# A change to a kernel

A Trainium2 kernel in Tile for eight cores. Each change is traced through the code before it is run; then its result is given, and at the end why.

## The inputs

From the reference program:

~~~python
kernel_name = 'mk_conv_preact_d2_conv_nchw384_ee4bc8'
~~~

The reference program's inputs, by name, type and shape, before any split over the cores:

~~~text
x: bfloat16 [16, 384, 32, 32]
L0_conv_qkv_w: bfloat16 [1152, 384]
L0_conv_proj_w: bfloat16 [384, 384]
L0_conv_proj_b: bfloat16 [384]
L1_conv_Wf: bfloat16 [384, 384]
L1_conv_bf: bfloat16 [384]
L1_conv_Wv: bfloat16 [384, 384]
L1_conv_bv: bfloat16 [384]
L1_conv_Wp: bfloat16 [384, 384]
L1_conv_bp: bfloat16 [384]
L1_conv_sim_alpha: bfloat16 [1]
L1_conv_sim_beta: bfloat16 [1]
~~~

## The kernel

This version passes the check below. Parts that the changes do not touch are left out, as marked.

~~~python
import concourse.bass as bass
import concourse.tile as tile
from concourse import mybir
from concourse.libnrt import (
    PhysicalAddress,
    get_dma_mask_from_physical,
    logical_to_physical_core_id,
)
BF = mybir.dt.bfloat16
F32 = mybir.dt.float32
AF = mybir.ActivationFunctionType
AL = mybir.AluOpType
AX = mybir.AxisListType
ET = mybir.EngineType
CORES = 8
P = 128
C = 384
KT = 3
N = 1024
HN = 512
HD0 = 32
SCALE = HD0 ** -0.5
EPS_GN = 1e-5
EPS2 = 1e-24
ALL = [list(range(CORES))]
def input_shard_spec():
    return {"x": (("core_a", "core_b"), None, None, None)}
def _phys(arm, rank):
    return logical_to_physical_core_id(
        arm.logical - arm.logical % CORES + rank, arm.node_id_4, trn_type="TRN2"
    )
def _bc(ap, axis, n):
    a = ap.unsqueeze(axis)
    shape = list(a.shape)
    shape[axis] = n
    return a.to_broadcast(shape)
class K:
    pass
def kernel(tc, ins, outs):
    nc = tc.nc
    out = outs[0]
    from contextlib import ExitStack
    with ExitStack() as keep, ExitStack() as es:
        _body(tc, nc, ins, out, keep, es)
class Step:
    def __init__(self, fn, pe=0, dve=0, need=0, gap=0, due=None, cols=None):
        self.cols = int(pe * 1.9) if cols is None else cols
        self.fn, self.pe, self.dve, self.need, self.gap, self.due = fn, pe, dve, need, gap, due
class Banks:
    def __init__(self, pool):
        self.pool, self.ids, self.pos = pool, [7], 0
    def use(self, ids):
        self.ids, self.pos = list(ids), 0
    def swap(self, old):
        b = self.ids[self.pos % len(self.ids)]
        rest = [self.ids[(self.pos + 1 + i) % len(self.ids)] for i in range(len(self.ids) - 1)]
        self.use(rest + ([] if old is None else [old]))
        return b
    def _next(self, dtype):
        b = self.ids[self.pos % len(self.ids)]
        self.pos += 1
        w = HN if dtype == F32 else 2 * HN
        return self.pool.tile([P, w], dtype, name=f"b{b}_{w}", offset=b * 2048)
    def full(self, dtype=F32):
        return self._next(dtype)
    def small(self, dtype=F32):
        return self._next(dtype)
class SafeBanks(Banks):
    def __init__(self, pool):
        self.pool = pool
    def _next(self, dtype):
        w = HN if dtype == F32 else 2 * HN
        return self.pool.tile([P, w], dtype, name=f"safe_{w}")
def _body(tc, nc, ins, out, keep, es):
# ... lines 75 to 82 left out
    bk = Banks(psum)
# ... lines 84 to 86 left out
    V, A, G, T = nc.vector, nc.scalar, nc.gpsimd, nc.tensor
    g = G
    rounds = []
    for idx, kind in enumerate(("whole", "half", "half")):
        r = K()
        r.idx, r.half, r.safe = idx, kind == "half", False
        r.nch = 1 if r.half else 2
        rounds.append(r)
    last = rounds[-1]
    def load_x(r):
        r.x = x3.tile([P, KT, N], BF, name="x")
# ... lines 98 to 114 left out
    wq3 = [d2.tile([P, KT, HN], BF, name="xn1"), d2.tile([P, KT, HN], BF, name="xn1"),
           d2.tile([P, KT, HN], BF, name="f2")]
# ... lines 117 to 121 left out
    for nm, tag in zip(names, ("f", "f", "y", "y")):
        wn[nm] = d2.tile([P, KT, HN], BF, name=tag)
        nc.sync.dma_start(wn[nm][:, :, 0:C], ins[nm].rearrange("(t p) c -> p t c", p=P))
    def vec(nm, eng):
        b = cp.tile([P, KT], BF, name="b_" + nm)
        with nc.allow_non_contiguous_dma(reason="bias vectors"):
            nc.sync.dma_start(b[:], ins[nm].rearrange("(k p) -> p k", p=P))
        f = cp.tile([P, KT], F32, name="f_" + nm)
        eng.tensor_copy(f[:], b[:])
        return f
    ident = cp.tile([P, P], BF, name="ident")
    V.memset(ident[:], 1.0)
    g.affine_select(
        out=ident[:], in_=ident[:], compare_op=AL.is_equal, fill=0.0, base=0,
        pattern=[[-1, P]], channel_multiplier=1,
    )
    def band(t, pattern, base, mult, width, value):
        V.memset(t, value)
        g.affine_select(
            out=t, in_=t, compare_op=AL.is_ge, fill=0.0, base=base,
            pattern=pattern, channel_multiplier=mult,
        )
        g.affine_select(
            out=t, in_=t, compare_op=AL.is_ge, fill=0.0, base=width - 1 - base,
            pattern=[[-s, n] for s, n in pattern], channel_multiplier=-mult,
        )
    neghalf = cp.tile([P, 32], F32, name="neghalf")
    V.memset(neghalf[:], -0.5)
    ind = cp.tile([P, KT, 32], F32, name="ind")
    band(ind[:], [[P, KT], [-12, 32]], 0, 1, 12, 1.0 / 12.0)
    indT = cp.tile([32, C], F32, name="indT")
    band(indT[:], [[1, C]], 0, -12, 12, 1.0)
    wqkvT = cp.tile([P, KT, 9 * P], BF, name="wqkvT")
    wT = {nm: cp.tile([P, KT, C], BF, name="T_" + nm) for nm in wn}
    pjT, wfT, wvT, wpT = (wT[n] for n in names)
    def tr_w(jobs, act=False):
        ps = bk.full(BF)
        for b, (src, _) in enumerate(jobs):
            for k in range(KT):
                T.transpose(
                    ps[:, b * HN + k * P : b * HN + (k + 1) * P], src[:, k * P : (k + 1) * P], ident[:]
                )
        for b, (_, dst) in enumerate(jobs):
            (A.copy if act else V.tensor_copy)(
                dst, ps[:, b * HN : b * HN + C].rearrange("p (k c) -> p k c", k=KT)
            )
    def tr_qkv(ts, act):
        tr_w([(wq3[t // 3][:, t % 3, 0:C], wqkvT[:, :, t * P : (t + 1) * P]) for t in ts], act)
    def group_aggr(st, nchunk):
        mv = sp.tile([P, KT, 2], F32, name="mv")
        for k in range(KT):
            V.bn_aggr(mv[:, k, :], st[:, k, 0:nchunk, :].rearrange("p n s -> p (n s)"))
        sq = sp.tile([P, KT], F32, name="sq")
        V.tensor_tensor(sq[:], mv[:, :, 0], mv[:, :, 0], op=AL.mult)
        V.tensor_tensor(mv[:, :, 1], mv[:, :, 1], sq[:], op=AL.add)
        return mv
    def group_stats(mv):
        ps = bk.small()
        for k in range(KT):
            T.matmul(
                ps[0:32, 0:2], lhsT=ind[:, k, :], rhs=mv[:, k, :], start=k == 0, stop=k == KT - 1
            )
        gs = sp.tile([32, 2], F32, name="gs")
        V.tensor_copy(gs[:], ps[0:32, 0:2])
        return gs
    def group_rstd(gs, on_pool=True):
        sq = sp.tile([32, 1], F32, name="gsq")
        V.tensor_tensor(sq[:], gs[:, 0:1], gs[:, 0:1], op=AL.mult)
        gr = sp.tile([32, 2], F32, name="gr")
        V.tensor_copy(gr[:, 0:1], gs[:, 0:1])
        va = sp.tile([32, 1], F32, name="va")
        V.scalar_tensor_tensor(va[:], gs[:, 1:2], EPS_GN, sq[:], op0=AL.add, op1=AL.subtract)
        if on_pool:
            g.tensor_tensor(gr[:, 1:2], va[:], neghalf[0:32, 0:1], op=AL.pow)
            return gr
        I32 = mybir.dt.int32
        y = sp.tile([32, 1], F32, name="gy")
        a = sp.tile([32, 1], F32, name="ga")
# ... lines 200 to 210 left out
    def group_coeffs(gr):
        ps = bk.small()
        for k in range(KT):
            T.matmul(
                ps[:, 2 * k : 2 * k + 2], lhsT=indT[:, k * P : (k + 1) * P], rhs=gr[:],
                start=True, stop=True,
            )
        co = sp.tile([P, KT, 2], F32, name="co")
        V.tensor_copy(co[:], ps[:, 0 : 2 * KT].rearrange("p (k s) -> p k s", k=KT))
        return co
    def bn1(r, k, h):
        if k + h == 0:
            r.st = sp.tile([P, KT, 2, 6], F32, name="st")
        if True:
            V.bn_stats(r.st[:, k, h, :], r.x[:, k, h * HN : (h + 1) * HN])
    def gn1m(r):
        r.mv = group_aggr(r.st, 2)
    def gn1a(r):
        r.gs = group_stats(r.mv)
    def gn1b(r):
        r.gr = group_rstd(r.gs)
    def gn1c(r):
        r.co = group_coeffs(r.gr)
    def xn1(r, k, eng):
        if k == 0:
            r.xn = d2.tile([P, KT, N], BF, name="xn")
        eng.tensor_scalar(
            r.xn[:, k, :], r.x[:, k, :], r.co[:, k, 0:1], r.co[:, k, 1:2],
            op0=AL.subtract, op1=AL.mult,
        )
    def alloc_qkv(r):
        h = "h" if r.half else ""
        pl = d2 if r.half else l1
        r.q = pl.tile([P, KT, r.nch * HN], BF, name="q" + h)
        r.k = x3.tile([P, KT, N], BF, name="k")
        r.v = x3.tile([P, 8, 12, 33], BF, name="v")
        g.memset(r.v[:, :, :, 32:33], 1.0)
        r.on = [None] * r.nch
        r.o = [None] * r.nch
    def qk_proj(r, dst, wt, t, ch, act=False):
        ps = bk.full()
        for k in range(KT):
            T.matmul(
                ps[:], lhsT=wqkvT[:, k, wt * P : (wt + 1) * P],
                rhs=r.xn[:, k, ch * HN : (ch + 1) * HN], start=k == 0, stop=k == KT - 1,
            )
        (A.copy if act else V.tensor_copy)(dst()[:, t, ch * HN : (ch + 1) * HN], ps[:])
    def v_proj(r, mt):
        ps = bk.full()
        for k in range(KT):
            T.matmul(
                ps[:, 0:C], lhsT=r.xn[:, k, mt * P : (mt + 1) * P],
                rhs=wqkvT[:, k, 6 * P : 9 * P], start=k == 0, stop=k == KT - 1,
            )
        V.tensor_copy(r.v[:, mt, :, 0:32], ps[:, 0:C].rearrange("p (h d) -> p h d", h=12))
    FULL = lambda fn, gap=0, due=None: Step(fn, 790, 690, 1, gap, due)
    def qstep(r, t, c):
        return FULL(lambda: qk_proj(r, lambda: r.q, t, t, c), 0, r.first + 24 * t + 96 * c)
    def kstep(r, t, c):
        return FULL(
            lambda: qk_proj(r, lambda: r.k, 3 + t, t, c), 0, r.first + 24 * t + 12 * c
        )
    def vstep(r, m):
        return Step(lambda: v_proj(r, m), 600, 560, 1, 0, r.first + 3 * m + (12 if r.idx == 0 else 4))
# ... lines 275 to 278 left out
            Step(lambda: gn1m(r), 0, 600, 0, 0), Step(lambda: gn1a(r), 80, 150, 1, 2),
            Step(lambda: gn1b(r), 0, 250, 0, 0), Step(lambda: gn1c(r), 80, 100, 1, 3),
        ]
        c += [Step(lambda k=k: xn1(r, k, V), 0, 450, 0, 0) for k in range(KT)]
        c += [Step(lambda: alloc_qkv(r))]
        q0 = qstep(r, 0, 0)
        q0.gap = 2
        c += [q0, kstep(r, 0, 0), kstep(r, 0, 1)]
        c += [vstep(r, m) for m in range(8)]
        for t in (1, 2):
            c += [qstep(r, t, 0), kstep(r, t, 0), kstep(r, t, 1)]
        return c
    rcall = cp.tile([P, 16, 12], F32, name="rcall")
    ogrp = K()
    ogrp.n, ogrp.id = 0, None
    def pv(r, ch, gi, m, i, pt, pi):
        if m == 0 and i == 0:
            b = bk.swap(ogrp.id)
            ogrp.id = b
            ogrp.bank = psum.tile([P, HN], F32, name=f"o_ps{b}", offset=b * 2048)
            ogrp.t = ogrp.bank[:, 0:396].rearrange("p (n h d) -> p n h d", n=4, h=3)
        for nt in range(4):
            T.matmul(
                ogrp.t[:, nt, i, :], lhsT=pt[:, pi, nt * P : (nt + 1) * P],
                rhs=r.v[:, m, 3 * gi + i, :], start=m == 0 and i == 0 and nt == 0,
                stop=m == 7, skip_group_check=True,
            )
        if m == 7 and i == 2:
            if gi == 0:
                r.on[ch] = x3.tile([P, 4, C], BF, name="on")
            rc = rcall[:, ogrp.n, :].rearrange("p (n h) -> p n h", n=4)
            ogrp.n += 1
            V.reciprocal(rc, ogrp.t[:, :, :, 32])
            V.tensor_tensor(
                r.on[ch][:, :, gi * 96 : (gi + 1) * 96].rearrange("p n (h d) -> p n h d", h=3),
                ogrp.t[:, :, :, 0:32], _bc(rc, 3, 32), op=AL.mult,
            )
    def warm(n):
        for _ in range(n):
            T.matmul(
                ogrp.bank[:, 396:512], lhsT=ident[:], rhs=wqkvT[:, 0, 0:116], start=False,
                stop=True, skip_group_check=True,
            )
    def o_tr(r, ch, cts, act=False):
        if 0 in cts:
            r.o[ch] = d2.tile([P, KT, HN], BF, name="o")
        ps = bk.full(BF)
        for b, ct in enumerate(cts):
            for nt in range(4):
                T.transpose(
                    ps[:, b * HN + nt * P : b * HN + (nt + 1) * P],
                    r.on[ch][:, nt, ct * P : (ct + 1) * P], ident[:],
                )
        n = len(cts)
        (A.copy if act else V.tensor_copy)(
            r.o[ch][:, cts[0] : cts[0] + n, :].rearrange("p c n -> p (c n)"), ps[:, 0 : n * HN]
        )
    def proj_res(r, ch, ot):
        if ot == 0:
            if ch == 0:
                r.x1 = [None] * r.nch
                r.st2 = sp.tile([P, KT, 2, 6], F32, name="st")
            r.x1[ch] = (d2 if ch == 0 else l1).tile([P, KT, HN], BF, name=f"x1_{ch}")
        ps = bk.full()
        for k in range(KT):
            T.matmul(
                ps[:], lhsT=pjT[:, k, ot * P : (ot + 1) * P],
                rhs=r.o[ch][:, k, :], start=k == 0, stop=k == KT - 1,
            )
        V.scalar_tensor_tensor(
            r.x1[ch][:, ot, :], ps[:], pb[:, ot : ot + 1], r.x[:, ot, ch * HN : (ch + 1) * HN],
            op0=AL.add, op1=AL.add,
        )
    def bn2(r, ch, ot):
        V.bn_stats(r.st2[:, ot, ch, :], r.x1[ch][:, ot, :])
    def gn2m(r):
        r.mv2 = group_aggr(r.st2, r.nch)
    def gn2a(r):
        r.gs2 = group_stats(r.mv2)
        if r.half:
            gs = r.gs2
            r.peer = sp.tile([32, 2], F32, name="peer")
            with tc.collective(
                replica_groups=ALL, shared_outs=[r.peer[:]], sems=1, alternate_barrier_sems=True
            ) as cc:
                (recv,) = cc.sems
                for arm in tc.SwitchCoreId([ET.Pool]):
                    rank = arm.logical % CORES
                    tgt = _phys(arm, rank ^ 1)
                    pa = PhysicalAddress.from_phys(tgt)
                    mask = get_dma_mask_from_physical(arm.pa.phys, tgt)
                    low = mask & -mask
                    cc.remote_dma(
                        r.peer[:], gs[:], remote_sem=recv, pid=pa.pnc, routing_id=pa.rid,
                        dma_engine_mask=low,
                    )
                cc.wait_inc(recv, 1, acquire=[r.peer[:]])
    def gn2b(r):
        gs = r.gs2
        if r.half:
            av = sp.tile([32, 2], F32, name="av")
            V.tensor_tensor(av[:], gs[:], r.peer[:], op=AL.add)
            gs = sp.tile([32, 2], F32, name="gs")
            V.tensor_scalar(gs[:], av[:], 0.5, None, op0=AL.mult)
        r.gr2 = group_rstd(gs, on_pool=r is last)
    def gn2c(r):
        r.co2 = group_coeffs(r.gr2)
    def l1_chain(r, ch, fast=False):
        s = K()
        S = []
        x1 = lambda: r.x1[ch]
        def norm2(k):
            if k == 0:
                s.xn = d2.tile([P, KT, HN], BF, name="xn1")
            V.tensor_scalar(
                s.xn[:, k, :].rearrange("p (f w h) -> p w f h", f=2, w=16),
                x1()[:, k, :].rearrange("p (w f h) -> p w f h", f=2, w=16),
                r.co2[:, k, 0:1], r.co2[:, k, 1:2], op0=AL.subtract, op1=AL.mult,
            )
        def pooled(k):
            if k == 0:
                s.xs = d2.tile([P, KT, 32], F32, name="xs")
                s.xp = d2.tile([P, KT, 32], BF, name="xp")
            v = x1()[:, k, :].rearrange("p (a w f h b) -> p f a h w b", a=4, w=4, f=2, b=4)
            for f in range(2):
                V.tensor_reduce(
                    s.xs[:, k, f * 16 : (f + 1) * 16].rearrange("p (a h) -> p a h", a=4),
                    v[:, f], axis=AX.XY, op=AL.add,
                )
        def pooled2():
            V.tensor_scalar(s.xs[:], s.xs[:], 1.0 / 16.0, None, op0=AL.mult)
            for k in range(KT):
                V.tensor_scalar(
                    s.xs[:, k, :], s.xs[:, k, :], r.co2[:, k, 0:1], r.co2[:, k, 1:2],
                    op0=AL.subtract, op1=AL.mult,
                )
            V.tensor_copy(s.xp[:], s.xs[:])
        def pooled_mm():
            ps = bk.small()
            for gi in range(4):
                for ct in range(KT):
                    T.matmul(
                        ps[:, ct * 32 + gi * 8 : ct * 32 + gi * 8 + 8],
                        lhsT=s.xT[:, gi, ct * P : (ct + 1) * P], rhs=pm[:], start=True, stop=True,
                    )
            s.xs = d2.tile([P, KT, 32], F32, name="xs")
            s.xp = d2.tile([P, KT, 32], BF, name="xp")
            v = ps[:, 0:96].rearrange("p (k m) -> p k m", k=KT)
            V.tensor_copy(s.xp[:], v)
            V.tensor_copy(s.xs[:], v)
        def fproj(dt):
            if dt == 0:
                s.f = d2.tile([P, KT, HN], BF, name="f")
                s.f2 = d2.tile([P, KT, HN], BF, name="f2")
            ps = bk.full()
            for k in range(KT):
                T.matmul(
                    ps[:], lhsT=wfT[:, k, dt * P : (dt + 1) * P], rhs=s.xn[:, k, :],
                    start=k == 0, stop=k == KT - 1,
                )
            if fast:
                A.activation(s.f[:, dt, :], ps[:], AF.Identity, bias=bf_[:, dt : dt + 1])
                V.tensor_tensor(s.f2[:, dt, :], s.f[:, dt, :], s.f[:, dt, :], op=AL.mult)
            else:
                V.tensor_scalar(s.f[:, dt, :], ps[:], bf_[:, dt : dt + 1], None, op0=AL.add)
                g.tensor_tensor(s.f2[:, dt, :], s.f[:, dt, :], s.f[:, dt, :], op=AL.mult)
        def xtr(g2):
            if g2 == 0:
                s.xT = d2.tile([P, 4, C], BF, name="xT")
            ps = bk.full(BF)
            for b in range(2):
                gi = 2 * g2 + b
                for k in range(KT):
                    T.transpose(
                        ps[:, b * HN + k * P : b * HN + (k + 1) * P],
                        s.xn[:, k, gi * P : (gi + 1) * P], ident[:],
                    )
            (A.copy if fast else V.tensor_copy)(
                s.xT[:, 2 * g2 : 2 * g2 + 2, :],
                ps[:].rearrange("p (b n) -> p b n", b=2)[:, :, 0:C],
            )
        def centers():
            ps = bk.small()
            for dt in range(KT):
                for k in range(KT):
                    T.matmul(
                        ps[:, dt * 32 : dt * 32 + 32], lhsT=wfT[:, k, dt * P : (dt + 1) * P],
                        rhs=s.xp[:, k, :], start=k == 0, stop=k == KT - 1,
                    )
            s.cen = d2.tile([P, KT, 32], F32, name="cen")
            V.tensor_tensor(
                s.cen[:], ps[:, 0:96].rearrange("p (k m) -> p k m", k=KT), _bc(bf_[:], 2, 32),
                op=AL.add,
            )
            s.c2 = d2.tile([P, KT, 32], F32, name="c2")
            V.tensor_tensor(s.c2[:], s.cen[:], s.cen[:], op=AL.mult)
        def norms():
            ps = bk.small()
            for k in range(KT):
                T.matmul(
                    ps[0:8, 32:64], lhsT=hm32[:, k, :], rhs=s.c2[:, k, :], start=k == 0, stop=k == KT - 1
                )
            for gi in range(4):
                for k in range(KT):
                    T.matmul(
                        ps[:, gi * 8 : gi * 8 + 8], lhsT=s.f2[:, k, gi * P : (gi + 1) * P],
                        rhs=hmb[:, k, :], start=k == 0, stop=k == KT - 1,
                    )
            s.nq = sp.tile([P, 64], F32, name="nq")
            V.memset(s.nq[:, 32:64], 1.0)
            V.tensor_scalar(s.nq[0:8, 32:64], ps[0:8, 32:64], EPS2, None, op0=AL.max)
            V.tensor_scalar(s.nq[:, 0:32], ps[:, 0:32], EPS2, None, op0=AL.max)
        def newton(it):
            I32 = mybir.dt.int32
            if it == 0:
                s.ny = sp.tile([P, 64], F32, name="ny")
                s.na = sp.tile([P, 64], F32, name="na")
                V.tensor_scalar(
                    s.na[:].bitcast(I32), s.nq[:].bitcast(I32), 1, None, op0=AL.logical_shift_right
                )
                V.tensor_scalar(
                    s.ny[:].bitcast(I32), s.na[:].bitcast(I32), -1.0, float(0x5F3759DF),
                    op0=AL.mult, op1=AL.add,
                )
            else:
                V.scalar_tensor_tensor(s.na[:], s.ny[:], -0.5, s.ny[:], op0=AL.mult, op1=AL.mult)
                V.tensor_tensor(s.na[:], s.na[:], s.nq[:], op=AL.mult)
                V.scalar_tensor_tensor(s.ny[:], s.na[:], 1.5, s.ny[:], op0=AL.add, op1=AL.mult)
            if it == 3:
                s.rt, s.rcn = s.ny[:, 0:32], s.ny[0:8, 32:64]
        def centers2():
            ps = bk.small()
            for k in range(KT):
                T.matmul(
                    ps[:, k * 32 : k * 32 + 32], lhsT=hmT[:, k * P : (k + 1) * P], rhs=s.rcn,
                    start=True, stop=True,
                )
            cen = d2.tile([P, KT, 2, 16], F32, name="cenn")
            V.tensor_tensor(
                cen[:].rearrange("p k f m -> p (k f m)"), s.cen[:].rearrange("p k m -> p (k m)"),
                ps[:, 0:96], op=AL.mult,
            )
            s.cbd = d2.tile([P, KT, 2, 8, 16], BF, name="cbd")
            for k in range(KT):
                (V if fast else g).tensor_tensor(
                    s.cbd[:, k], _bc(cen[:, k], 2, 8), _bc(_bc(hm32[:, k, :], 1, 2), 3, 16),
                    op=AL.mult,
                )
        v3 = lambda t: t[:].rearrange("p (a m) -> p a m", m=16)
        def sims():
            ps = bk.full()
            for gi in range(4):
                for k in range(KT):
                    T.matmul(
                        ps[:, gi * P : (gi + 1) * P], lhsT=s.f[:, k, gi * P : (gi + 1) * P],
                        rhs=s.cbd[:, k, gi // 2].rearrange("p h m -> p (h m)"),
                        start=k == 0, stop=k == KT - 1,
                    )
            s.sg = d2.tile([P, HN], F32, name="sg")
            V.tensor_tensor(v3(s.sg), v3(ps), _bc(s.rt, 2, 16), op=AL.mult)
        def tanh():
            A.activation(s.sg[:], s.sg[:], AF.Tanh, bias=abh[:, 1:2], scale=abh[:, 0:1])
        def arg1():
            V.tensor_scalar(s.sg[:], s.sg[:], 0.5, 0.5, op0=AL.mult, op1=AL.add)
            s.mx = sp.tile([P, 32], F32, name="mx")
            V.tensor_reduce(s.mx[:], v3(s.sg), axis=AX.X, op=AL.max)
        def arg2():
            s.eq = d2.tile([P, HN], BF, name="eq")
            V.tensor_tensor(v3(s.eq), v3(s.sg), _bc(s.mx[:], 2, 16), op=AL.is_equal)
            s.wr = d2.tile([P, HN], BF, name="wr")
            g.tensor_tensor(v3(s.wr), v3(s.eq), _bc(ramp[:], 1, 32), op=AL.mult)
        def arg3():
            s.wm = sp.tile([P, 32], F32, name="wm")
            V.tensor_reduce(s.wm[:], v3(s.wr), axis=AX.X, op=AL.max)
        def arg4():
            V.tensor_tensor(v3(s.eq), v3(s.wr), _bc(s.wm[:], 2, 16), op=AL.is_equal)
            s.w = d2.tile([P, 4, P], BF, name="w")
            g.tensor_tensor(
                s.w[:].rearrange("p g (h m) -> p (g h) m", m=16), v3(s.eq), _bc(s.mx[:], 2, 16),
                op=AL.mult,
            )
        def wtrans():
            ps = bk.small(BF)
            for gi in range(4):
                T.transpose(ps[:, gi * P : (gi + 1) * P], s.w[:, gi, :], ident[:])
            s.wt = d2.tile([P, HN], BF, name="wt")
            (A.copy if fast else V.tensor_copy)(s.wt[:], ps[:, 0:HN])
        def xagg(cts):
            if 0 in cts:
                s.xa = d2.tile([P, KT, 2 * P], BF, name="xa")
# ... lines 569 to 584 left out
            for b, ct in enumerate(cts):
                for f in range(2):
                    V.tensor_tensor(
                        s.xa[:, ct, f * P : (f + 1) * P].rearrange("p (h m) -> p h m", h=8),
                        ps[:, (2 * b + f) * P : (2 * b + f + 1) * P].rearrange("p (h m) -> p h m", h=8),
                        _bc(s.xs[:, ct, f * 16 : f * 16 + 16], 1, 8), op=AL.add,
                    )
            if len(cts) == 1:
                s1 = sp.tile([P, 2], F32, name="s1")
                V.tensor_scalar(s1[:], ps[:, 256:258], 1.0, None, op0=AL.add)
                s.ri = sp.tile([P, 2], F32, name="ri")
                V.reciprocal(s.ri[:], s1[:])
        def agg(dts):
            if 0 in dts:
                s.abd = d2.tile([P, KT, 2 * P], BF, name="abd")
            ps = bk.full()
            for b, dt in enumerate(dts):
                for k in range(KT):
                    T.matmul(
                        ps[:, b * 256 : (b + 1) * 256], lhsT=wvT[:, k, dt * P : (dt + 1) * P],
                        rhs=s.xa[:, k, :], start=k == 0, stop=k == KT - 1,
                    )
            v4 = lambda t: t.rearrange("p (f h m) -> p f h m", f=2, h=8)
            for b, dt in enumerate(dts):
                V.tensor_tensor(
                    v4(s.abd[:, dt, :]), v4(ps[:, b * 256 : (b + 1) * 256]),
                    _bc(_bc(hmb[:, dt, :], 1, 2), 3, 16), op=AL.mult,
                )
        def gmat(f):
# ... lines 614 to 616 left out
            for k in range(KT):
                T.matmul(
                    ps[:, 0:C], lhsT=s.abd[:, k, f * P : (f + 1) * P], rhs=wpT[:, k, :],
                    start=k == 0, stop=k == KT - 1,
                )
            s.gs[f] = d2.tile([P, C], BF, name="gs_")
            V.scalar_tensor_tensor(
                s.gs[f][:], ps[:, 0:C], s.ri[:, f : f + 1], bvg[:], op0=AL.mult, op1=AL.add
            )
        def outp(ot):
            if ot == 0:
                s.y = d2.tile([P, KT, HN], BF, name="y")
            ps = bk.full()
            for f in range(2):
                T.matmul(
                    ps[:, f * 256 : (f + 1) * 256], lhsT=s.gs[f][:, ot * P : (ot + 1) * P],
                    rhs=s.wt[:, f * 256 : (f + 1) * 256], start=True, stop=True,
                )
            vw = lambda t, f: t[:, ot, :].rearrange("p (w f h) -> p f w h", f=2, w=16)[:, f]
            for f in range(2):
                V.scalar_tensor_tensor(
                    vw(s.y, f), ps[:, f * 256 : (f + 1) * 256].rearrange("p (w h) -> p w h", w=16),
                    bp_[:, ot : ot + 1], vw(x1(), f), op0=AL.add, op1=AL.add,
                )
        def sims_f(f):
            if f == 0:
                s.sg = d2.tile([P, HN], F32, name="sg")
                s.eq = d2.tile([P, HN], BF, name="eq")
                s.wr = d2.tile([P, HN], BF, name="wr")
                s.w = d2.tile([P, 4, P], BF, name="w")
                s.wt = d2.tile([P, HN], BF, name="wt")
                s.mx = sp.tile([P, 32], F32, name="mx")
                s.wm = sp.tile([P, 32], F32, name="wm")
                s.xa = d2.tile([P, KT, 2 * P], BF, name="xa")
                s.abd = d2.tile([P, KT, 2 * P], BF, name="abd")
                s.ri = sp.tile([P, 2], F32, name="ri")
                s.gs = [None, None]
            ps = bk.full()
            for j in range(2):
                gi = 2 * f + j
                for k in range(KT):
                    T.matmul(
                        ps[:, j * P : (j + 1) * P], lhsT=s.f[:, k, gi * P : (gi + 1) * P],
                        rhs=s.cbd[:, k, f].rearrange("p h m -> p (h m)"),
                        start=k == 0, stop=k == KT - 1,
                    )
            sl = slice(f * 256, (f + 1) * 256)
            V.tensor_tensor(
                hv(s.sg[:, sl]), hv(ps[:, 0:256]), _bc(s.rt[:, f * 16 : f * 16 + 16], 2, 16),
                op=AL.mult,
            )
            A.activation(s.sg[:, sl], s.sg[:, sl], AF.Tanh, bias=abh[:, 1:2], scale=abh[:, 0:1])
        hv = lambda t: t.rearrange("p (a m) -> p a m", m=16)
        def args_f(f):
            sl, sm = slice(f * 256, (f + 1) * 256), slice(f * 16, f * 16 + 16)
            sg, eq, wr = hv(s.sg[:, sl]), hv(s.eq[:, sl]), hv(s.wr[:, sl])
            V.tensor_scalar(s.sg[:, sl], s.sg[:, sl], 0.5, 0.5, op0=AL.mult, op1=AL.add)
            V.tensor_reduce(s.mx[:, sm], sg, axis=AX.X, op=AL.max)
            V.tensor_tensor(eq, sg, _bc(s.mx[:, sm], 2, 16), op=AL.is_equal)
            V.tensor_tensor(wr, eq, _bc(ramp[:], 1, 16), op=AL.mult)
            V.tensor_reduce(s.wm[:, sm], wr, axis=AX.X, op=AL.max)
            V.tensor_tensor(eq, wr, _bc(s.wm[:, sm], 2, 16), op=AL.is_equal)
            V.tensor_tensor(
                hv(s.w[:, 2 * f : 2 * f + 2, :].rearrange("p g n -> p (g n)")), eq,
                _bc(s.mx[:, sm], 2, 16), op=AL.mult,
            )
        def agg_f(f):
            ps = bk.full()
            for ct in range(KT):
                for j in range(2):
                    T.matmul(
                        ps[:, ct * P : (ct + 1) * P],
                        lhsT=s.xT[:, 2 * f + j, ct * P : (ct + 1) * P], rhs=s.w[:, 2 * f + j, :],
                        start=j == 0, stop=j == 1,
                    )
            for j in range(2):
                T.matmul(
                    ps[:, C : C + 1], lhsT=s.w[:, 2 * f + j, :], rhs=ones1[:],
                    start=j == 0, stop=j == 1,
                )
            fs = slice(f * P, (f + 1) * P)
            v4 = lambda t: t.rearrange("p k (h m) -> p k h m", h=8)
            V.tensor_tensor(
                v4(s.xa[:, :, fs]), v4(ps[:, 0:C].rearrange("p (k n) -> p k n", k=KT)),
                _bc(s.xs[:, :, f * 16 : f * 16 + 16], 2, 8), op=AL.add,
            )
            pt = bk.full(BF)
            for j in range(2):
                T.transpose(pt[:, j * P : (j + 1) * P], s.w[:, 2 * f + j, :], ident[:])
            A.copy(s.wt[:, f * 256 : (f + 1) * 256], pt[:, 0:256])
            p2 = bk.full()
            for dt in range(KT):
                for k in range(KT):
                    T.matmul(
                        p2[:, dt * P : (dt + 1) * P], lhsT=wvT[:, k, dt * P : (dt + 1) * P],
                        rhs=s.xa[:, k, fs], start=k == 0, stop=k == KT - 1,
                    )
            V.tensor_tensor(
                v4(s.abd[:, :, fs]), v4(p2[:, 0:C].rearrange("p (k n) -> p k n", k=KT)),
                _bc(hmb[:], 3, 16), op=AL.mult,
            )
            s1 = sp.tile([P, 1], F32, name="s1f")
            V.tensor_scalar(s1[:], ps[:, C : C + 1], 1.0, None, op0=AL.add)
            V.reciprocal(s.ri[:, f : f + 1], s1[:])
            gmat(f)
        def outp_f(ot):
            if ot == 0:
                s.y = d2.tile([P, KT, HN], BF, name="y")
            ps = bk.full()
            vw = lambda t, f: t[:, ot, :].rearrange("p (w f h) -> p f w h", f=2, w=16)[:, f]
            for f in range(2):
                o = ps[:, f * 256 : (f + 1) * 256]
                T.matmul(
                    o.rearrange("p (w h) -> p w h", w=16), lhsT=ident[:], rhs=vw(x1(), f),
                    start=True, stop=False,
                )
                T.matmul(
                    o, lhsT=s.gs[f][:, ot * P : (ot + 1) * P], rhs=s.wt[:, f * 256 : (f + 1) * 256],
                    start=False, stop=True,
                )
            for f in range(2):
                o = ps[:, f * 256 : (f + 1) * 256].rearrange("p (w h) -> p w h", w=16)
                if ot == 1:
                    V.tensor_scalar(vw(s.y, f), o, bp_[:, ot : ot + 1], None, op0=AL.add)
                else:
                    A.activation(vw(s.y, f), o, AF.Identity, bias=bp_[:, ot : ot + 1])
        pool_steps = [Step(lambda k=k: pooled(k), 0, 700) for k in range(KT)]
        if fast:
            S += [Step(lambda k=k: norm2(k)) for k in range(KT)] + [Step(pooled2)]
            S += [Step(centers)]
            S += [Step(lambda d=d: fproj(d)) for d in range(KT)]
            S += [Step(norms)] + [Step(lambda i=i: newton(i)) for i in range(4)] + [Step(centers2)]
            S += [Step(lambda f=f: sims_f(f)) for f in range(2)]
            S += [Step(lambda q=q: xtr(q)) for q in range(2)]
            S += [Step(lambda: args_f(0)), Step(lambda: agg_f(0))]
            S += [Step(lambda: args_f(1)), Step(lambda: agg_f(1))]
            S += [Step(lambda o=o: outp_f(o)) for o in range(KT)]
            S += [Step(lambda: send(r, ch, s))]
            return pool_steps, S
        S += [Step(lambda k=k: norm2(k), 0, 400) for k in range(KT)]
        S += [FULL(lambda d=d: fproj(d), 1 if d == 0 else 0) for d in range(KT)]
        S[3:3] = [Step(lambda: xtr(0), 400, 550, 1, 1, cols=0), Step(lambda: xtr(1), 400, 550, 1, cols=0)]
        S += [Step(pooled_mm, 300, 200, 1, cols=96)]
        S += [Step(centers, 230, 350, 1, 1), Step(norms, 410, 250, 1, 1, cols=96)]
        S += [Step(lambda i=i: newton(i), 0, 450 if i == 0 else 700, 0, 1) for i in range(4)]
# ... lines 762 to 777 left out
    def send(r, ch, s):
        pieces = [(k, k + 1) for k in range(KT)] if r is last else [(0, KT)]
        lands = [
            nc.dram_tensor(f"land_{r.idx}_{ch}_{a}", [CORES, P, (b - a) * HN], BF) for a, b in pieces
        ]
        of = out.rearrange("b (k p) h w -> b p k (h w)", p=P)
        def dst(rank, a, b):
            pair, half = rank // 2, rank % 2
            if r.half:
                n, c = 4 * pair + 1 + r.idx, half
            else:
                n, c = 4 * pair + half, ch
            return of[n, :, a:b, c * HN : (c + 1) * HN]
        def dst2(par, k):
            n, c = (1 + r.idx, par) if r.half else (par, ch)
            return of[n::4, :, k, c * HN : (c + 1) * HN].rearrange("b p n -> p b n")
        for a, b in pieces:
            nc.sync.dma_start(dst(0, a, b), s.y[:, a:b, :])
        with tc.collective(
            replica_groups=ALL, shared_outs=[t[:, :, :] for t in lands], sems=len(pieces),
            alternate_barrier_sems=True,
        ) as cc:
            for arm in tc.SwitchCoreId([ET.Pool, ET.SP]):
# ... lines 801 to 826 left out
    def send_all(r, ch, s):
        every = gp.tile([P, CORES, KT * HN], BF, name="every")
        with tc.collective(
            replica_groups=ALL, shared_outs=[every[:]], sems=1, alternate_barrier_sems=True
        ) as cc:
            (recv,) = cc.sems
# ... lines 833 to 844 left out
    def guard_local():
        lo = cp.tile([P, 192], BF, name="lo")
        rc = rcall[:].rearrange("p a b -> p (a b)")
        V.tensor_scalar(lo[:], rc, 1e-30, None, op0=AL.is_ge)
        V.scalar_tensor_tensor(lo[:], rc, 1e20, lo[:], op0=AL.is_le, op1=AL.mult)
        okp = sp.tile([P, 1], F32, name="okp")
        V.tensor_reduce(okp[:], lo[:], axis=AX.X, op=AL.min)
        late_consts.okp = okp
    def guard_exchange():
        ps = bk.small()
        okb = sp.tile([P, 1], BF, name="okb")
        V.tensor_copy(okb[:], late_consts.okp[:])
        T.matmul(ps[0:1, 0:1], lhsT=okb[:], rhs=ones1[:], start=True, stop=True)
        mine = cp.tile([1, 1], F32, name="mine")
        V.tensor_copy(mine[:], ps[0:1, 0:1])
        every = cp.tile([1, CORES, 1], F32, name="evok")
        with tc.collective(
            replica_groups=ALL, shared_outs=[every[:]], sems=1, alternate_barrier_sems=True
        ) as cc:
            (recv,) = cc.sems
# ... lines 865 to 871 left out
        bad = cp.tile([1, 1], mybir.dt.int32, name="bad")
        g.tensor_scalar(bad[:], ev[:, 0:1], -1.0, float(CORES * P), op0=AL.mult, op1=AL.add)
        late_consts.bad = bad
    def safe_attn(r, ch):
        r.on[ch] = x3.tile([P, 4, C], BF, name="on")
        for nt in range(4):
            n0 = ch * HN + nt * P
            for hd in range(12):
                j, t = 32 * (hd % 4), hd // 4
                sps = psum.tile([P, N], F32, name="ssafe")
                for mh in range(2):
                    T.matmul(
                        sps[:, mh * HN : (mh + 1) * HN], lhsT=r.q[j : j + 32, t, n0 : n0 + P],
                        rhs=r.k[j : j + 32, t, mh * HN : (mh + 1) * HN], start=True, stop=True,
                    )
                mx = sp.tile([P, 1], F32, name="smx")
                V.tensor_reduce(mx[:], sps[:], axis=AX.X, op=AL.max)
                nm = sp.tile([P, 1], F32, name="snm")
                V.tensor_scalar(nm[:], mx[:], -SCALE, None, op0=AL.mult)
                pr = pp.tile([P, N], BF, name="psafe")
                A.activation(pr[:], sps[:], AF.Exp, bias=nm[:], scale=SCALE)
                tp = psum.tile([P, N], BF, name="tsafe")
                for m in range(8):
                    T.transpose(tp[:, m * P : (m + 1) * P], pr[:, m * P : (m + 1) * P], ident[:])
                pt = pp.tile([P, N], BF, name="ptsafe")
                A.copy(pt[:], tp[:])
                ops = psum.tile([P, HN], F32, name="osafe")
# ... lines 899 to 903 left out
                rc = sp.tile([P, 1], F32, name="src")
# ... lines 905 to 908 left out
    def safe_round(idx):
        r = K()
        r.idx, r.half, r.safe, r.nch, r.first = idx, False, True, 2, 0
        load_x(r)
        for k in range(KT):
# ... lines 914 to 947 left out
    )
    bk.use([7, 6, 3, 4, 5])
    for k in range(KT):
        for h in range(2):
            bn1(r0, k, h)
    alloc_qkv(r0)
    for ts in ((0, 3), (6, 7), (8, 1), (4,)):
        tr_qkv(ts, True)
    gn1m(r0)
    gn1a(r0)
    gn1b(r0)
    gn1c(r0)
    for k in range(KT):
        xn1(r0, k, V)
    qk_proj(r0, lambda: r0.q, 0, 0, 0, act=True)
    qk_proj(r0, lambda: r0.k, 3, 0, 0)
    late_consts = K()
    hm32 = cp.tile([P, KT, 8], F32, name="hm32")
    hmb = cp.tile([P, KT, 8], BF, name="hmb")
    hmT = cp.tile([8, C], F32, name="hmT")
    ones1 = cp.tile([P, 1], BF, name="ones1")
    ramp = cp.tile([P, 16], BF, name="ramp")
    bvg = cp.tile([P, C], F32, name="bvg")
    abh = cp.tile([P, 2], F32, name="abh")
    ab = cp.tile([P, 2], BF, name="ab")
# ... lines 973 to 979 left out
    pm = cp.tile([P, 8], BF, name="pm")
    pm32 = cp.tile([P, 8], F32, name="pm32")
    for a in range(2):
        V.tensor_reduce(
            pm32[:, 4 * a : 4 * a + 4],
            ident[:, 64 * a : 64 * a + 64].rearrange("p (w h b) -> p h w b", w=4, b=4),
            axis=AX.XY, op=AL.add,
        )
# ... lines 988 to 995 left out
    def mk_bvg():
        bvbd = d2.tile([P, KT, 8, 16], BF, name="abd")
# ... lines 998 to 1019 left out
        def __init__(self, steps, start, then=None):
            self.steps, self.at, self.then = list(steps), start, then
            if self.steps:
                self.at += self.steps[0].gap
        def take(self, slot):
            st = self.steps.pop(0)
            st.chain = self
            if self.steps:
                self.at = slot + self.steps[0].gap
            return st
    s0 = [kstep(r0, 0, 1)] + [vstep(r0, m) for m in range(8)]
    s0 += [kstep(r0, 1, 0), qstep(r0, 1, 0), kstep(r0, 1, 1)]
    s0 += [Step(lambda: tr_qkv((2, 5), False), 400, 650, 1, cols=0)]
    s0 += [kstep(r0, 2, 0), qstep(r0, 2, 0), kstep(r0, 2, 1)]
    s0 += [qstep(r0, t, 1) for t in range(KT)]
# ... lines 1035 to 1061 left out
        for ot in range(KT):
# ... lines 1063 to 1074 left out
    BUDGET, WARM = (760, 1450), 900
    spent_pe = spent_dve = 0.0
    bk.use([5, 7, 6])
    def start_l1(rr):
        for c in range(rr.nch):
            chains.append(Chain(l1_chain(rr, c), cur[0] + 1 + 2 * c))
# ... lines 1081 to 1096 left out
    for si, (u0, us) in enumerate(slots):
# ... lines 1098 to 1102 left out
        s1 = psum.tile([P, HN], F32, name="s1", offset=2 * 2048)
        sb = 3 * (si % 2)
        s2 = psum.tile([P, 2, HN], F32, name=f"s2_{sb}", offset=sb * 2048)
        for p, (r, ch, gi, m, i) in enumerate(us):
            hd = 3 * gi + i
            j, t = 32 * (hd % 4), hd // 4
            T.matmul(
                s2[:, p - 1, :] if p else s1[:], lhsT=r.k[j : j + 32, t, m * P : (m + 1) * P],
                rhs=r.q[j : j + 32, t, ch * HN : (ch + 1) * HN], start=True, stop=True,
            )
        p1 = pp.tile([P, 1, HN], BF, name="p1")
        A.activation(p1[:, 0], s1[:], AF.Exp, scale=SCALE)
        p2 = pp.tile([P, 2, HN], BF, name="p2")
        A.activation(p2[:], s2[:], AF.Exp, scale=SCALE)
        lag = 4 if si < 4 else 2
        for p, u in enumerate(us):
            pvq.append((si + lag, (*u, p2, p - 1) if p else (*u, p1, 0)))
        cols = used = 0
        spent_pe = max(spent_pe - BUDGET[0], -900)
        spent_dve = max(spent_dve - BUDGET[1] + debt[0], -1500)
        debt[0] = 0
        picks = []
        for c in list(chains):
            while (
                c.steps and c.at <= si
                and used + c.steps[0].need <= (1 if hold[0] == si - 1 else 2)
                and (c.steps[0].pe == 0 or spent_pe < (2000 if early else 300))
                and (c.steps[0].dve == 0 or spent_dve < (2000 if early else 600))
            ):
                st = c.take(si)
                picks.append(st)
                used += st.need
                cols += st.cols
                spent_pe += st.pe
                spent_dve += st.dve
        pvs(si)
        for st in picks:
            if st.need:
                st.fn()
        for st in picks:
            if not st.need:
                st.fn()
        for c in list(chains):
            if not c.steps and c.then is not None:
                c.then()
        chains = [c for c in chains if c.steps]
        if si > 8 and cols + prev_cols < WARM:
            add = min(10, (WARM - cols - prev_cols + 115) // 116)
            warm(add)
            cols += 116 * add
        prev_cols = cols
    man.close()
    while pvq:
        pv(*pvq.pop(0)[1])
    rest = [st for c in chains for st in c.steps]
    bk.use([7, 5, 0, 1, 2, 3, 4])
    r = last
    pools, chain = l1_chain(r, 0, fast=True)
    o_tr(r, 0, (2,), act=True)
    r.x1 = [d2.tile([P, KT, HN], BF, name="x1_0")]
    r.st2 = sp.tile([P, KT, 2, 6], F32, name="st")
    pss = []
    for ot in range(KT):
        ps = bk.full()
        pss.append(ps)
        T.matmul(ps[:], lhsT=ident[:], rhs=r.x[:, ot, 0:HN], start=True, stop=False)
        for k in range(2):
            T.matmul(
                ps[:], lhsT=pjT[:, k, ot * P : (ot + 1) * P], rhs=r.o[0][:, k, :],
                start=False, stop=False,
            )
    for ot in range(KT):
        ps = pss[ot]
        T.matmul(
            ps[:], lhsT=pjT[:, 2, ot * P : (ot + 1) * P], rhs=r.o[0][:, 2, :], start=False, stop=True
        )
        A.activation(r.x1[0][:, ot, :], ps[:], AF.Identity, bias=pb[:, ot : ot + 1])
        bn2(r, 0, ot)
    gn2m(r)
    gn2a(r)
    chain = pools + [Step(lambda: gn2b(r)), Step(lambda: gn2c(r))] + chain
    chain[22:22] = [Step(guard_local), Step(guard_exchange)]
    while chain or rest:
        for q in (chain, rest):
            if q:
                q.pop(0).fn()
    bad = nc.values_load(
        late_consts.bad[0:1, 0:1],
        skip_runtime_bounds_check_because="the value is only compared with 0",
    )
    es.close()
    with tc.If(bad != 0):
        with ExitStack() as es2:
            pool = lambda name, bufs: es2.enter_context(tc.sbuf_pool(name=name, bufs=bufs))
            pp, x3, d2, l1 = pool("probs2", 2), pool("x32", 1), pool("d22", 2), pool("l1s2", 1)
            sp, gp = pool("small2", 2), pool("gather", 1)
            psum = es2.enter_context(tc.psum_pool(name="ps2", bufs=1))
            bk = SafeBanks(psum)
            for idx in range(2):
                safe_round(idx)
~~~

## The check

Each version is built for the chip and then run in the instruction-level simulator with its race detector on. The run must end, and the outputs must be finite and agree with the reference within bounds. A version can fail by a data race, a semaphore race, a deadlock, NaN or inf, wrong values, a read of memory that it has not written, or a refusal by the build. The simulator fills memory that was never written with NaN and refuses most reads of bytes that still belong to an earlier tile. Tile gives a tile its slot at its first write; tiles of one tag take their slots in the order in which the code first writes them, while other ready work may be reordered; a deadlock over slots is found when the kernel is built.

## Change 1, to the kernel above

~~~diff
--- before.py
+++ after.py
@@ -319,6 +319,15 @@
                 ogrp.bank[:, 396:512], lhsT=ident[:], rhs=wqkvT[:, 0, 0:116], start=False,
                 stop=True, skip_group_check=True,
             )
+    def warm_on(t, n):
+        fp = t.dtype != BF
+        w = min(32 if fp else 116, t.shape[1])
+        for _ in range(n):
+            T.matmul(
+                ogrp.bank[0 : 32 if fp else P, 396 : 396 + w],
+                lhsT=ind[:, 0, :] if fp else ident[:], rhs=t[:, 0:w], start=False,
+                stop=True, skip_group_check=True,
+            )
     def o_tr(r, ch, cts, act=False):
         if 0 in cts:
             r.o[ch] = d2.tile([P, KT, HN], BF, name="o")
@@ -439,6 +448,7 @@
             if fast:
                 A.activation(s.f[:, dt, :], ps[:], AF.Identity, bias=bf_[:, dt : dt + 1])
                 V.tensor_tensor(s.f2[:, dt, :], s.f[:, dt, :], s.f[:, dt, :], op=AL.mult)
+                warm_on(s.f[:, dt, :], 2)
             else:
                 V.tensor_scalar(s.f[:, dt, :], ps[:], bf_[:, dt : dt + 1], None, op0=AL.add)
                 g.tensor_tensor(s.f2[:, dt, :], s.f[:, dt, :], s.f[:, dt, :], op=AL.mult)
@@ -504,6 +514,8 @@
                 V.scalar_tensor_tensor(s.na[:], s.ny[:], -0.5, s.ny[:], op0=AL.mult, op1=AL.mult)
                 V.tensor_tensor(s.na[:], s.na[:], s.nq[:], op=AL.mult)
                 V.scalar_tensor_tensor(s.ny[:], s.na[:], 1.5, s.ny[:], op0=AL.add, op1=AL.mult)
+            if fast:
+                warm_on(s.ny[:], 6)
             if it == 3:
                 s.rt, s.rcn = s.ny[:, 0:32], s.ny[0:8, 32:64]
         def centers2():
@@ -665,16 +677,22 @@
                 hv(s.sg[:, sl]), hv(ps[:, 0:256]), _bc(s.rt[:, f * 16 : f * 16 + 16], 2, 16),
                 op=AL.mult,
             )
+            warm_on(s.sg[:, sl], 4)
             A.activation(s.sg[:, sl], s.sg[:, sl], AF.Tanh, bias=abh[:, 1:2], scale=abh[:, 0:1])
+            warm_on(s.sg[:, sl], 4)
         hv = lambda t: t.rearrange("p (a m) -> p a m", m=16)
         def args_f(f):
             sl, sm = slice(f * 256, (f + 1) * 256), slice(f * 16, f * 16 + 16)
             sg, eq, wr = hv(s.sg[:, sl]), hv(s.eq[:, sl]), hv(s.wr[:, sl])
             V.tensor_scalar(s.sg[:, sl], s.sg[:, sl], 0.5, 0.5, op0=AL.mult, op1=AL.add)
             V.tensor_reduce(s.mx[:, sm], sg, axis=AX.X, op=AL.max)
+            warm_on(s.mx[:, sm], 10)
             V.tensor_tensor(eq, sg, _bc(s.mx[:, sm], 2, 16), op=AL.is_equal)
+            warm_on(s.eq[:, sl], 3)
             V.tensor_tensor(wr, eq, _bc(ramp[:], 1, 16), op=AL.mult)
+            warm_on(s.wr[:, sl], 3)
             V.tensor_reduce(s.wm[:, sm], wr, axis=AX.X, op=AL.max)
+            warm_on(s.wm[:, sm], 10)
             V.tensor_tensor(eq, wr, _bc(s.wm[:, sm], 2, 16), op=AL.is_equal)
             V.tensor_tensor(
                 hv(s.w[:, 2 * f : 2 * f + 2, :].rearrange("p g n -> p (g n)")), eq,
@@ -700,6 +718,7 @@
                 v4(s.xa[:, :, fs]), v4(ps[:, 0:C].rearrange("p (k n) -> p k n", k=KT)),
                 _bc(s.xs[:, :, f * 16 : f * 16 + 16], 2, 8), op=AL.add,
             )
+            warm_on(s.xa[:, 0, fs], 2)
             pt = bk.full(BF)
             for j in range(2):
                 T.transpose(pt[:, j * P : (j + 1) * P], s.w[:, 2 * f + j, :], ident[:])
@@ -715,6 +734,7 @@
                 v4(s.abd[:, :, fs]), v4(p2[:, 0:C].rearrange("p (k n) -> p k n", k=KT)),
                 _bc(hmb[:], 3, 16), op=AL.mult,
             )
+            warm_on(s.abd[:, 0, fs], 4)
             s1 = sp.tile([P, 1], F32, name="s1f")
             V.tensor_scalar(s1[:], ps[:, C : C + 1], 1.0, None, op0=AL.add)
             V.reciprocal(s.ri[:, f : f + 1], s1[:])
@@ -1155,7 +1175,7 @@
     while pvq:
         pv(*pvq.pop(0)[1])
     rest = [st for c in chains for st in c.steps]
-    bk.use([7, 5, 0, 1, 2, 3, 4])
+    bk.use([b for b in (7, 6, 5, 0, 1, 2, 3, 4) if b != ogrp.id])
     r = last
     pools, chain = l1_chain(r, 0, fast=True)
     o_tr(r, 0, (2,), act=True)
@@ -1178,8 +1198,10 @@
         )
         A.activation(r.x1[0][:, ot, :], ps[:], AF.Identity, bias=pb[:, ot : ot + 1])
         bn2(r, 0, ot)
+        warm_on(r.x1[0][:, ot, :], 8)
     gn2m(r)
     gn2a(r)
+    warm_on(r.x1[0][:, 2, :], 40)
     chain = pools + [Step(lambda: gn2b(r)), Step(lambda: gn2c(r))] + chain
     chain[22:22] = [Step(guard_local), Step(guard_exchange)]
     while chain or rest:
~~~

### Trace

1. The diff, hunk by hunk.
   - New `warm_on(t, n)`: n matmuls with `start=False` into `ogrp.bank` columns 396 to 396+w. The bf16 form uses `ident` (128 output partitions, w up to 116). The fp32 form uses `ind[:, 0, :]` (32 output partitions, w up to 32).
   - `fproj` fast branch: 2 on `s.f`. `newton`: 6 on `s.ny` if `fast`.
   - `sims_f`: 4 on `s.sg` before the Tanh and 4 after it. `args_f`: on `s.mx`, `s.eq`, `s.wr`, `s.wm`.
   - `agg_f`: 2 on `s.xa`, 4 on `s.abd`.
   - Tail: the bank list becomes {7,6,5,0,1,2,3,4} without `ogrp.id`. There are 8 matmuls per `ot` on `r.x1[0]`, and 40 more after `gn2a`.
   - No semaphore, pool tag or tile is added.

2. Are the operands legal? For `s.ny`, an F32 [128, 64] tile, w = min(32, 64) = 32. lhsT is [128, 32], rhs is [128, 32], and the output is `ogrp.bank[0:32, 396:428]`. For `s.mx[:, sm]`, w = 16 and the output is 32 by 16. For `s.f[:, dt, :]`, w = 116, lhsT is 128 by 128, and the output is columns 396 to 511. That ends exactly at column 512 of an F32 `[P, HN]` tile, so it stays in one 2 KiB bank. Both dtype pairs already multiply in the kernel: `group_stats` multiplies fp32 by `ind`, and `warm` multiplies bf16 by `ident`. The contraction is 128 partitions from partition 0 in every case. Legal.

3. Do all slices give two dimensions? `s.xa[:, 0, fs]` and `s.abd[:, 0, fs]` are [128, 128]. `r.x1[0][:, 2, :]` is [128, 512]. `s.sg[:, sl]` is [128, 256], and `s.eq` and `s.wr` are alike. `t.shape[1]` is the free size each time. The names `ogrp`, `ind`, `ident` and `BF` exist before any call, and `ogrp.bank` is set by the first `pv`.

4. Are the bytes read written first, under that tile?
   - `s.f[:, dt, :]` is written by the `A.activation` two lines above.
   - `s.ny` at `it == 0` is written over all 64 columns through the int32 view, and is rewritten at 1, 2 and 3 before the call.
   - `s.sg[:, sl]`: the call reads its columns 0 to 31, inside the 256 that `V.tensor_tensor` has just written.
   - `s.mx[:, sm]` and `s.wm[:, sm]` follow their reductions. `s.eq` follows its `is_equal`, and `s.wr` follows its product.
   - `s.xa[:, 0, fs]` and `s.abd[:, 0, fs]` are written over all three k by the instruction just above the call.
   - `r.x1[0][:, 2, :]` is written at `ot` = 2, before the 40.

   Each is a read after write that Tile tracks and gives a wait.

5. Do the new PE reads race with later overwrites? `s.sg` is overwritten by the Tanh after 4 PE reads, then by the `0.5, 0.5` scaling after 4 more. `s.eq` is rewritten by the second `is_equal` after 3 PE reads. `s.ny` is rewritten in the next Newton trip after 6. Each is a write after read on a pool tile, within Tile's tracking. No raw semaphore is involved, and none sits inside `tc.collective`, since the 40 follow the return of `gn2a`.

6. Which bits do the `start=False` writes meet? The last `pv` group opens with `start=m == 0 and i == 0 and nt == 0` on all 128 partitions. The Trainium skill's PSUM page says that this clears the whole bank's written bits in the quadrants written, data kept. Columns 396 to 511 then have clear bits, so the first write there, by `warm` or `warm_on`, overwrites rather than adding to NaN. Later ones add. The fp32 form touches only partitions 0 to 31, where the bits are then set and the data finite.

7. Could the sums overflow? The largest operand is `s.ny`, about 1/sqrt(1e-24) = 1e12 at most, because `s.nq` is clamped at `EPS2`. A sum of 128 products with 1/12 or 0, over 24 calls, stays near 1e14. The bf16 terms are small. Finite, and no line reads columns 396 and above.

8. Do the added writes disturb the attention result? `ogrp.t` covers columns 0 to 395. The final `V.reciprocal` and `V.tensor_tensor` read it before any `warm_on`. None has `start=True`, so no bits are cleared. PE writes and DVE reads of one bank are a collision hazard, but they are on one tensor, and Tile serialises same-bank accesses of two engines within a tensor.

9. Does another tile take the same bank in the tail? The old list omitted 6. If `ogrp.id` were 5 or 7, the old list would hand that bank out while `warm_on` still wrote to it. The new expression removes exactly `ogrp.id`, computed after `while pvq`, so after the last swap. `Banks.swap` is called only in `pv`, and the queue is empty, so the id stays fixed. The slot loop uses 0 and 1, 2, 3 and 4 for scores, leaving 5, 6 and 7, so the id is one of those three. The list then holds 7 banks, as before. If the id is 6, the list is [7, 5, 0, 1, 2, 3, 4], identical to the old one.

10. Is bank 6 free if it is newly listed? It then held either an earlier `o_ps6` or a `bk` tile, both released after their last access. A new tile at that offset waits for that release. `pss` holds 3 of the 7, and `agg_f` uses `ps`, `pt` and `p2` and keeps `ps` for the `s1` line. Interleaved `rest` steps take one or two more. No ring of seven is outrun by a held tile that nothing frees.

11. Can the added PE waits close a cycle? PE waits for ACT's `x1` or DVE's `mx`, and those depend on PE matmuls written earlier. Were any slot lifetimes lengthened? `s.f` is read later by `sims_f`, `s.ny` through `s.rt`, `s.mx` and `s.wm` by later DVE lines, `s.eq` by the `w` product, `s.xa` by the p2 matmuls, `s.abd` in the `gmat` call that follows, and `x1` by `outp_f`. Each new read precedes an existing last read, so no release moves past a later allocation of its tag. Only the `o_ps` tile lives longer, and step 9 removes its bank from circulation.

12. Does `chain[22:22]` shift? No `Step` is added, so the guard steps keep their place. `safe_round` comes after `es.close()`, with a new PSUM pool, so the longer-lived bank cannot reach it.

13. Lines left out: the interior of `gmat`, `send` and `guard_exchange`, and the pool sizes; the verdict does not use them.

14. Weighing: no fault was found. The riskiest new access is the long series of `start=False` writes into the last attention bank while other tiles rotate. It is closed by `if b != ogrp.id`, with the opening `start` of the last group covering the bits. The forecast is that the version passes.

Verdict before the run: it passes the check (chance of passing: 88 in 100).

### Result

The version passed the check.

## Why change 1 passed

A near version read memory that it had not written, or went out of bounds:

~~~text
concourse.bass_interp.WorkerFailure: Worker process crashed during simulation: 1 (exit code 1), 2 (exit code 1), 3 (exit code 1), 4 (exit code 1), 5 (exit code 1), 6 (exit code 1), 7 (exit code 1), 8 (exit code 1)
Worker 1 raised RuntimeError: Attempt to read data for sbuf tensor st_6846 (id: 440) accessed memory that's potentially conflicting with
- st_1006 (line 223, id: 115)
(The other workers' errors are in this exception's `raised`, and on stderr.)
~~~

From that version to this one:

~~~diff
--- before.py
+++ after.py
@@ -321,10 +321,10 @@
             )
     def warm_on(t, n):
-        if t.dtype != BF:
-            t = t.bitcast(BF)
-        w = min(116, t.shape[1])
+        fp = t.dtype != BF
+        w = min(32 if fp else 116, t.shape[1])
         for _ in range(n):
             T.matmul(
-                ogrp.bank[:, 396 : 396 + w], lhsT=ident[:], rhs=t[:, 0:w], start=False,
+                ogrp.bank[0 : 32 if fp else P, 396 : 396 + w],
+                lhsT=ind[:, 0, :] if fp else ident[:], rhs=t[:, 0:w], start=False,
                 stop=True, skip_group_check=True,
             )
@@ -1202,6 +1202,5 @@
     gn2m(r)
     gn2a(r)
-    warm_on(r.gs2[:], 0)
-    warm_on(r.st2[:, 0].rearrange("p n s -> p (n s)"), 40)
+    warm_on(r.x1[0][:, 2, :], 40)
     chain = pools + [Step(lambda: gn2b(r)), Step(lambda: gn2c(r))] + chain
     chain[22:22] = [Step(guard_local), Step(guard_exchange)]
~~~

The riskiest edit is the filler matmul at the end of the tail, because each read must stay inside bytes that its own tile has written. The new `warm_on(r.x1[0][:, 2, :], 40)` reads columns 0 to 115 of a slice that `A.activation(r.x1[0][:, ot, :], ...)` filled at `ot` = 2.

The near version read `r.st2[:, 0]` flattened over both chunks: 2 × 6 fp32, or 24 bf16 columns after its bitcast. `last` is a half round, so `nch` is 1, and `bn2(r, 0, ot)` writes chunk 0 alone. Chunk 1, 6 fp32 per partition, was never written in that tile. `gn2m` was safe because `group_aggr` slices `0:nchunk`.

The message fits. `st_6846` is `r.st2`, the only tile of the tag "st" that the near version newly reads. `st_1006` is an earlier tile of that tag: line 223, counted from the printed line marks, is the `r.st = sp.tile(...)` line in `bn1`. Its bytes were still in the slot. The deciding rule is the checker's: it refuses most reads of bytes that still belong to an earlier tile, this matmul's among them.

The near version also read fp32 data as bf16 halves. The `fp` branch with `ind` removes that; no message shows what it would have done (not run).

The other risk is the bank. `if b != ogrp.id` keeps the bank being written out of the rotation, and columns 396 and up lie outside `ogrp.t`.

On a chip. No chip run of this version is shown, and a pass in the simulator leaves that open.

The trace in hindsight. The forecast was right. Step 4 decided it, by finding a writer for each slice that it lists. Its `r.x1[0][:, 2, :]` line closes the place where the near version failed. Steps 6, 8 and 9 close the bank side.

One number is false. Step 7 says the sum "stays near 1e14". A column of `ind[:, 0, :]` has at most 12 entries of 1/12, so one matmul adds about 1e12 at most and the 24 matmuls on `s.ny` about 2.4e13. It is still finite.

The run settles the doubts about operand legality, slot waits and the added bank under the checker. Step 13's list of left-out lines is incomplete: parts of `xagg`, of the chain that is not `fast` and of the slot loop are also left out, so step 9's statement that `Banks.swap` is called only in `pv` covers the printed lines alone. Step 10 estimated the interleaved `rest` steps at "one or two more" without a count.

To carry over. When dummy matmuls are added that read live tiles, check that each slice read was written in full in that same tile. Look first at tiles with a chunk axis that a shorter round fills only in part, such as `[P, KT, 2, 6]` with `nch` = 1.
